# A change to a kernel

A Trainium2 kernel in raw Bass. Each change is traced through the code before it is run; then its result is given, and at the end why.

## The inputs

From the reference program:

~~~python
kernel_name = 'mk_conv_preact_d4_conv_nhwc192_1e7ddb'
~~~

The reference program's inputs, by name, type and shape:

~~~text
x: float32 [4, 64, 64, 192]
L0_conv_in_proj_weight: float32 [768, 192]
L0_conv_out_proj_weight: float32 [192, 384]
L0_conv_x_proj_weight: float32 [4, 44, 384]
L0_conv_dt_projs_weight: float32 [4, 384, 12]
L0_conv_dt_projs_bias: float32 [4, 384]
L0_conv_A_logs: float32 [1536, 16]
L0_conv_Ds: float32 [1536]
L0_conv_out_norm_weight: float32 [384]
L0_conv_out_norm_bias: float32 [384]
L1_conv_in_proj_w: float32 [768, 192]
L1_conv_conv_w: float32 [384, 1, 3, 3]
L1_conv_conv_b: float32 [384]
L1_conv_x_proj_w: float32 [4, 44, 384]
L1_conv_dt_w: float32 [4, 384, 12]
L1_conv_dt_bias: float32 [4, 384]
L1_conv_A_logs: float32 [1536, 16]
L1_conv_Ds: float32 [1536]
L1_conv_ln_w: float32 [384]
L1_conv_ln_b: float32 [384]
L1_conv_out_proj_w: float32 [192, 384]
L2_conv_in_proj_w: float32 [768, 192]
L2_conv_conv_w: float32 [384, 1, 3, 3]
L2_conv_conv_b: float32 [384]
L2_conv_x_proj_weight: float32 [4, 128, 384]
L2_conv_dt_projs_weight: float32 [4, 384, 96]
L2_conv_dt_projs_bias: float32 [4, 384]
L2_conv_A_logs: float32 [1536, 16]
L2_conv_Ds: float32 [1536]
L2_conv_ln_gamma: float32 [384]
L2_conv_ln_beta: float32 [384]
L2_conv_out_proj_w: float32 [192, 384]
L3_conv_in_proj_w: float32 [768, 192]
L3_conv_conv_w: float32 [3, 3, 1, 384]
L3_conv_conv_b: float32 [384]
L3_conv_x_proj_weight: float32 [4, 44, 384]
L3_conv_dt_projs_weight: float32 [4, 384, 12]
L3_conv_dt_projs_bias: float32 [4, 384]
L3_conv_A_logs: float32 [1536, 16]
L3_conv_Ds: float32 [1536]
L3_conv_ln_gamma: float32 [384]
L3_conv_ln_beta: float32 [384]
L3_conv_out_proj_w: float32 [192, 384]
~~~

## The kernel

This version passes the check below. Parts that the changes do not touch are left out, as marked.

~~~python
import numpy as np
import concourse.bass as bass
from concourse import mybir
from contextlib import ExitStack
F32 = mybir.dt.float32
ALU = mybir.AluOpType
ACT = mybir.ActivationFunctionType
AX = mybir.AxisListType
P = 128
IMAGES, H, W = 4, 64, 64
L = H * W
DM, DI, NS, K = 192, 384, 16, 4
GROUPS = 32
CB = 96
NCB = DM // CB
NDB = DI // P
T = 512
NCH = L // T
RW = T // W
SG = 4
NG = NS // SG
ITEMS = NG * NDB
RING = 4
TP = T + 2
PW = W + 2
TAPS = 9
PE_TAPS = 4
GN_EPS = 1e-5
LN_EPS = (1e-6, 1e-6, 1e-5, 1e-5)
RANK = (12, 12, 96)
MAX_LOG = 83.0
LN_SLACK = 2.0 ** -23
V_DTB = 0
V_D = V_DTB + K * NDB
V_ALOG = V_D + K * NDB
V_LNW = V_ALOG + K * NDB * NS
V_LNB = V_LNW + NDB
V_CB = V_LNB + NDB
V_TAP = V_CB + NDB
V_ALL = V_TAP + NDB * TAPS
def wait(eng, sem, value):
    if not (isinstance(value, int) and value <= 0):
        eng.wait_ge(sem, value)
def build(nc, x_in, ident_in, group_in, ones_in, w_in, w_out, w_xp, w_dt, vecs, out):
    ctx = ExitStack()
    with ctx:
        def sb(name, shape):
            return ctx.enter_context(nc.sbuf_tensor(name, shape, F32))
# ... lines 49 to 67 left out
        skip_w = pad[:, :, L:L + P]
        regA = sb("regA", [P, 2 * 2 * SG * T + RING * SG * TP])
        regB = sb("regB", [P, 2 * 2 * NDB * T + T + 2 * 2 * T + 2 * SG * TP])
        xT = regA[0:CB, 0:NCB * L].rearrange("p (c t) -> p c t", c=NCB)
        spare = regA[:, NCB * L:2 * NCB * L]
        bc = regA[:, 0:4 * SG * T].rearrange("p (q b n t) -> p q b n t", q=2, b=2, n=SG)
        ring = regA[:, 4 * SG * T:].rearrange("p (r n t) -> p r n t", r=RING, n=SG)
        runs = slice(1, 1 + T)
        o = 0
        dt = regB[:, o:o + 2 * NDB * T].rearrange("p (q d t) -> p q d t", q=2, d=NDB); o += 2 * NDB * T
# ... lines 78 to 95 left out
        ps = ctx.enter_context(nc.psum_tensor("ps", [P, 8, T], F32))
        xd_dram = [nc.dram_tensor(f"xd_{l}", (K, NCH, RANK[l] + 2 * NS, T), F32).ap() for l in range(3)]
        x_dram = nc.dram_tensor("x_keep", (CB, NCB, L), F32).ap()
        sems = [ctx.enter_context(nc.semaphore(f"s{i}")) for i in range(32)]
        all_sems = range(sems[0].num, sems[-1].num + 1)
        assert [s.num for s in sems] == list(all_sems)
        def image_of(ap, b):
            return ap[bass.ds(b, 1)].rearrange("o p c t -> (o p) c t")
        def chunk_stats(c, sem):
            for cb in range(NCB):
                nc.vector.bn_stats(x_stats[:, cb, bass.ds(c, 1), :].rearrange("p o s -> p (o s)"),
                                   xT[:, cb, bass.ds(c * T, T)]).then_inc(sem, 1)
        def in_order(view, k, d, n):
            at = n if k < 2 else n * -1 + (NCH - 1)
            v = view[:, d, :]
            if k % 2 == 0:
                return v[:, bass.ds(at * T, T)]
            return v.rearrange("p (h w) -> p w h", w=W)[:, bass.ds(at * RW, RW), :]
        def as_chunk(tile, k):
            return tile if k % 2 == 0 else tile.rearrange("p (w h) -> p w h", h=H)
        with nc.Block(no_gpsimd_drain=True) as block:
            loaded, = sems[:1]
            @block.sync
            def _(sp):
                sp.dma_start(ident[:], ident_in).then_inc(loaded, 16)
                sp.dma_start(group_mean[:], group_in).then_inc(loaded, 16)
                sp.dma_start(chan_mean[:], ones_in).then_inc(loaded, 16)
                sp.wait_ge(loaded, 48)
            @block.vector
            def _(dve):
                nc.vector.memset(gn_eps[:], GN_EPS)
        nc.all_engine_barrier(sems_to_clear=all_sems)
        def norm_conv(l, b):
# ... lines 129 to 133 left out
            XN_FREE, PAD_FREE = 2, 2
            CV_FREE = 2 * NDB
            DT_TAPS = TAPS - PE_TAPS
            STEP_FREE = CV_FREE * DT_TAPS
            with nc.Block(no_gpsimd_drain=True) as block:
                @block.sync
                def _(sp):
                    if l == 0:
                        for h, loaded in enumerate((x_half0, x_half1)):
                            at = slice(h * L // 2, (h + 1) * L // 2)
                            sp.dma_start(xT[:, :, at], image_of(x_in, b)[:, :, at]).then_inc(loaded, 16)
                    sp.dma_start(in_w, w_in[l]).then_inc(in_loaded, 16)
                    sp.dma_start(vec[:], vecs[l]).then_inc(w_ready, 16)
                    sp.dma_start(out_w, w_out[l]).then_inc(w_ready, 16)
                    if not last:
                        M = RANK[l] + 2 * NS
                        sp.dma_start(xp_w[:, :, :, 0:M], w_xp[l][:, 0:2]).then_inc(w_ready, 16)
                        sp.dma_start(dt_w[0:RANK[l]], w_dt[l][:, 0:2]).then_inc(w_ready, 16)
                    if l in (1, 2):
                        sp.dma_start(x_dram, xT).then_inc(x_saved, 16)
                        sp.wait_ge(x_saved, 16)
                    if l == 0:
                        sp.wait_ge(x_half0, 16)
                        sp.wait_ge(x_half1, 16)
                    sp.wait_ge(in_loaded, 16)
                    sp.wait_ge(w_ready, weights)
                @block.gpsimd
                def _(pool):
                    if conv:
                        v = pad[:].rearrange("p d (h w) -> p d h w", w=PW)
                        nc.gpsimd.memset(v[:, :, 0, :], 0.0).then_inc(border, 1)
                        nc.gpsimd.memset(v[:, :, PW - 1, :], 0.0).then_inc(border, 1)
                        nc.gpsimd.memset(v[:, :, 1:PW - 1, 0], 0.0).then_inc(border, 1)
                        nc.gpsimd.memset(v[:, :, 1:PW - 1, PW - 1], 0.0).then_inc(border, 1)
                @block.vector
                def _(dve):
                    dve.sem_inc(pad_made, PAD_FREE)
# ... lines 171 to 178 left out
                    for cb in range(NCB):
                        nc.vector.bn_aggr(gn_chan[:, cb, :],
                                          x_stats[:, cb].rearrange("p n s -> p (n s)")
                                          ).then_inc(sum_made, 1)
                    dve.wait_ge(sum_mm, 1)
                    nc.vector.tensor_scalar(gn_mean[:], ps[0:CB, 6, 0:NCB], -1.0, None,
                                            ALU.mult).then_inc(mean_made, 1)
                    dve.wait_ge(mean_made, 1)
                    nc.vector.tensor_tensor(gn_dev[:], gn_chan[:, :, 0], gn_mean[:],
                                            ALU.add).then_inc(mean_made, 1)
                    dve.wait_ge(mean_made, 2)
                    for cb in range(NCB):
                        nc.vector.scalar_tensor_tensor(
                            gn_sum[:, cb:cb + 1], gn_dev[:, cb:cb + 1], gn_dev[:, cb:cb + 1],
                            gn_chan[:, cb, 1:2], ALU.mult, ALU.add).then_inc(sq_made, 1)
                    dve.wait_ge(rstd_made, 1)
                    nc.vector.tensor_tensor(gn_bias[:], gn_mean[:], gn_rstd[:],
                                            ALU.mult).then_inc(bias_made, 1)
                    dve.wait_ge(w_ready, weights)
                    nc.vector.memset(ln_eps[:], LN_EPS[l]).then_inc(dve_own, 1)
                    dv = vec[:, V_D:V_D + K * NDB].rearrange("p (k d) -> p d k", k=K)
                    nc.vector.tensor_reduce(dsum[:], dv, AX.X, ALU.add).then_inc(dve_own, 1)
                    if last:
                        dve.wait_ge(dve_own, 2)
                        nc.vector.tensor_scalar(dsum[:], dsum[:], 1.0 / K, None, ALU.mult)
                    else:
                        al = vec[:, V_ALOG:V_ALOG + K * NDB * NS]
                        av = a_neg[:].rearrange("p k d n -> p (k d n)")
                        nc.vector.tensor_scalar(av, al, MAX_LOG, None, ALU.min).then_inc(dve_own, 1)
                    v = pad[:].rearrange("p d (h w) -> p d h w", w=PW)
                    if conv:
                        dve.wait_ge(border, 4)
                    with dve.Fori(0, NCH // 2) as j:
                        for q in range(2):
# ... lines 213 to 218 left out
                            else:
                                dst = u[:, :, bass.ds(c * T, T)]
                            nc.vector.tensor_copy(dst, src).then_inc(pad_made, 1)
                    if not last:
                        dve.wait_ge(a_made, 1)
                        nc.vector.tensor_scalar(av, av, -1.0, None, ALU.mult)
                    if not conv:
                        return
                    dve.wait_ge(pad_made, PAD_FREE + NCH)
                    with dve.Fori(0, NCH // 2) as j:
                        for q in range(2):
                            c = j * 2 + q
                            for s in range(DT_TAPS):
                                tap = PE_TAPS + s
                                for d in range(NDB):
# ... lines 234 to 241 left out
                                    else:
                                        dve.wait_ge(cv_step, STEP_FREE + c * NDB * DT_TAPS
                                                    + NDB * (s - 1) + d + 1)
                                        part = dst
                                    nc.vector.scalar_tensor_tensor(
                                        dst, src, wt, part, ALU.mult, ALU.add).then_inc(cv_step, 1)
                @block.scalar
                def _(act):
                    if conv:
                        act.sem_inc(cv_used, CV_FREE)
                    nc.scalar.preload_act_table_set("natural_log_exp_and_others")
                    act.wait_ge(var_mm, 1)
                    nc.scalar.activation(gn_rstd[:], ps[0:CB, 6, 0:NCB], ACT.Ln,
                                         bias=gn_eps[:]).then_inc(act_own, 1)
                    act.wait_ge(act_own, 1)
                    nc.scalar.activation(gn_rstd[:], gn_rstd[:], ACT.Exp,
                                         scale=-0.5).then_inc(rstd_made, 1)
                    act.wait_ge(bias_made, 1)
                    with act.Fori(0, NCH // 2) as j:
                        for q in range(2):
                            c = j * 2 + q
                            act.wait_ge(in_mm, c + 1)
                            for cb in range(NCB):
                                nc.scalar.activation(xn[:, q, cb, :], xT[:, cb, bass.ds(c * T, T)],
                                                     ACT.Identity, bias=gn_bias[:, cb:cb + 1],
                                                     scale=gn_rstd[:, cb:cb + 1]).then_inc(xn_made, 1)
                    if not last:
                        act.wait_ge(dve_own, 3)
                        av = a_neg[:].rearrange("p k d n -> p (k d n)")
                        nc.scalar.activation(av, av, ACT.Exp).then_inc(a_made, 1)
                    if not conv:
                        return
                    nc.scalar.preload_act_table_set("silu_and_others")
                    act.wait_ge(w_ready, weights)
                    for tap in range(PE_TAPS):
                        for d in range(NDB):
                            j = V_TAP + d * TAPS + tap
                            nc.scalar.activation(tap_w[:, tap, d, :], ident[:], ACT.Copy,
                                                 scale=vec[:, j:j + 1]).then_inc(tap_made, 1)
                    with act.Fori(0, NCH // 2) as j:
                        for q in range(2):
                            c = j * 2 + q
                            for d in range(NDB):
                                act.wait_ge(cv_step, STEP_FREE + c * NDB * DT_TAPS
                                            + NDB * (DT_TAPS - 1) + d + 1)
                                nc.scalar.activation(u[:, d, bass.ds(c * T, T)], cv[:, q, d, :],
                                                     ACT.Silu, bias=vec[:, V_CB + d:V_CB + d + 1]
                                                     ).then_inc(cv_used, 1)
                @block.tensor
                def _(pe):
                    pe.sem_inc(in_mm, XN_FREE)
                    pe.wait_ge(sum_made, NCB)
                    nc.tensor.matmul(ps[0:CB, 6, 0:NCB], group_mean[:], gn_chan[:, :, 0],
                                     start=True, stop=True).then_inc(sum_mm, 1)
                    pe.wait_ge(mean_made, 1)
                    pe.wait_ge(sq_made, NCB)
                    nc.tensor.matmul(ps[0:CB, 6, 0:NCB], group_mean[:], gn_sum[:],
                                     start=True, stop=True).then_inc(var_mm, 1)
                    pe.wait_ge(in_loaded, 16)
                    with pe.Fori(0, NCH // 2) as j:
                        for q in range(2):
                            c = j * 2 + q
                            pe.wait_ge(xn_made, c * NCB + NCB)
                            pe.wait_ge(pad_made, c + 1)
                            for d in range(NDB):
                                for cb in range(NCB):
                                    last_mm = nc.tensor.matmul(
                                        ps[:, 3 * q + d, :], in_w[:, cb, d * P:(d + 1) * P],
                                        xn[:, q, cb, :], start=cb == 0, stop=cb == NCB - 1)
                            last_mm.then_inc(in_mm, 1)
                    if not conv:
                        return
                    v = pad[:].rearrange("p d (h w) -> p d h w", w=PW)
                    pe.wait_ge(tap_made, PE_TAPS * NDB)
                    pe.wait_ge(border, 4)
                    pe.wait_ge(pad_made, PAD_FREE + NCH)
                    with pe.Fori(0, NCH // 2) as j:
                        for q in range(2):
                            c = j * 2 + q
                            for d in range(NDB):
                                pe.wait_ge(cv_step, c * NDB * DT_TAPS + d + 1)
                                for tap in range(PE_TAPS):
                                    last_mm = nc.tensor.matmul(
                                        ps[:, 3 * q + d, :].rearrange("p (r w) -> p r w", w=W),
                                        tap_w[:, tap, d, :],
                                        v[:, d, bass.ds(c * RW + tap // 3, RW), tap % 3:tap % 3 + W],
                                        start=tap == 0, stop=tap == PE_TAPS - 1)
                                last_mm.then_inc(cv_mm, 1)
            nc.all_engine_barrier(sems_to_clear=all_sems)
        def scan(l):
            R = RANK[l]
            M = R + 2 * NS
            (bc_q0, bc_q1, dts_loaded, padded, xd_mm, xd_copied, xd_pre, xd_stored, z_mm, z_read,
             sp_abs, sp_exp, sp_ready, sp_half, dt_made, dtu_made, b_made, a_made, scanned,
             carried, g_made, y_mm, y_kept, xw_loaded, dw_loaded) = sems[:25]
            bc_loaded = (bc_q0, bc_q1)
            Y_BANK, X_BANK = 4, 7
            PADS = 4
            PRE_FREE = 2
            COPIED = PRE_FREE + NCH
            PE_Z = 0
            ACT_SP = (3, 5, 7)
            DVE_SP = (5, 7, 9)
            POOL_SP = (None, 8, 10)
            PE_XD, ACT_XD = 5, 10
            PE_Y = 3 * NDB
            ACT_Y = (2, 3, 4)
            def chunk(k, n, half):
                return k, n, half, k * NCH + n
            def chunks(eng, step):
                for k in range(K):
                    before = chunk(k - 1, NCH - 1, NCH // 2 - 1) if k else None
                    after = chunk(k + 1, 0, 0) if k + 1 < K else None
                    step(chunk(k, 0, 0), before, chunk(k, 1, 0), 0)
                    with eng.Fori(0, NCH // 2 - 1) as j:
                        c = [chunk(k, j * 2 + i, j + i // 2) for i in range(4)]
                        step(c[1], c[0], c[2], 1)
                        step(c[2], c[1], c[3], 0)
                    step(chunk(k, NCH - 1, NCH // 2 - 1), chunk(k, NCH - 2, NCH // 2 - 1), after, 1)
            def xd_of(k, n):
                return xd_dram[l][k][bass.ds(n, 1)].rearrange("o m t -> (o m) t")
            def make_dtu(eng, c, d, par):
                k, n, _, S = c
                eng.wait_ge(dt_made, S * NDB + d + 1)
                eng.tensor_tensor(as_chunk(dtu[:, par, d, :], k), as_chunk(dt[:, par, d, :], k),
                                  in_order(u, k, d, n), ALU.mult).then_inc(dtu_made, 1)
            with nc.Block(no_gpsimd_drain=True) as block:
                @block.sync
                def _(sp):
                    def load_dts(c):
                        k, n, _, S = c
                        wait(sp, z_mm, NDB * S)
                        sp.dma_start(dts[0:R], xd_of(k, n)[0:R]).then_inc(dts_loaded, 16)
                    sp.sem_inc(xd_pre, 16 * PRE_FREE)
                    for n in range(NCH):
                        sp.wait_ge(xd_copied, PRE_FREE + n + 1)
                        sp.wait_ge(xd_pre, (PRE_FREE + n) * 16)
                        sp.dma_start(xd_of(0, n), xd_sb2[0:M, n % 2, :]).then_inc(xd_pre, 16)
                    sp.wait_ge(xd_pre, (PRE_FREE + NCH) * 16)
                    load_dts(chunk(0, 0, 0))
                    def step(this, before, after, par):
                        k, n, _, S = this
                        if isinstance(n, int) and n == 0 and 0 < k < K - 1:
                            sp.wait_ge(xd_mm, k * NCH + NCH)
                            sp.dma_start(xp_w[:, (k + 1) % 2, :, 0:M], w_xp[l][:, k + 1]
                                         ).then_inc(xw_loaded, 16)
                            sp.wait_ge(z_mm, NDB * k * NCH)
                            sp.dma_start(dt_w[0:R, (k + 1) % 2], w_dt[l][:, k + 1]
                                         ).then_inc(dw_loaded, 16)
                        if after:
                            if after[0]:
                                sp.wait_ge(xd_stored, (after[3] - NCH + 1) * 16)
                            load_dts(after)
                        for g in range(NG):
                            wait(sp, b_made, (S * NG + g - 1) * NDB)
                            wait(sp, g_made, (S * NG + g - 1) * NDB)
                            src = xd_of(k, n)[R:M].rearrange("(b g n) t -> g b n t", b=2, g=NG)[g]
                            for b in range(2):
                                sp.dma_start(bc[:, g % 2, b], src[b].partition_broadcast(P)
                                             ).then_inc(bc_loaded[g % 2], 16)
                    chunks(sp, step)
                @block.tensor
                def _(pe):
                    def project_x(k, n, bank):
                        if k > 1:
                            pe.wait_ge(xw_loaded, (k - 1) * 16)
                        for d in range(NDB):
                            mm = nc.tensor.matmul(as_chunk(ps[0:M, bank, :], k),
                                                  xp_w[:, k % 2, d, 0:M], in_order(u, k, d, n),
                                                  start=d == 0, stop=d == NDB - 1)
                        mm.then_inc(xd_mm, 1)
                    def project_dt(c, d):
                        k, n, half, S = c
                        wait(pe, z_read, (S - 1) * NDB + d + 1)
                        if d == 0:
                            if k > 1:
                                pe.wait_ge(dw_loaded, (k - 1) * 16)
                            pe.wait_ge(dts_loaded, (S + 1) * 16)
                        nc.tensor.matmul(ps[:, d, :], dt_w[0:R, k % 2, d * P:(d + 1) * P],
                                         dts[0:R], start=True, stop=True).then_inc(z_mm, 1)
                    with pe.Fori(0, NCH // 2) as j:
                        for q in range(2):
                            n = j * 2 + q
                            pe.wait_ge(xd_copied, n + 1)
                            project_x(0, n, 3 + 4 * q)
                    for d in range(NDB):
                        project_dt(chunk(0, 0, 0), d)
                    def step(this, before, after, par):
                        k, n, _, S = this
                        for i in range(ITEMS):
                            g, d = divmod(i, NDB)
                            if after and i == PE_Z:
                                for dn in range(NDB):
                                    project_dt(after, dn)
                            if i == PE_XD and k + 1 < K:
                                pe.wait_ge(xd_copied, S + COPIED)
                                project_x(k + 1, n, X_BANK)
                            if g == 0:
                                wait(pe, y_kept, (S - 1) * NDB + d + 1)
                            if i - d == PE_Y:
                                if k == 0:
                                    w, src = skip_w[:, d, :], u
                                else:
                                    w, src = ident[:], y_acc
                                    pe.wait_ge(y_kept, S * NDB)
                                nc.tensor.matmul(as_chunk(ps[:, Y_BANK + d, :], k), w,
                                                 in_order(src, k, d, n), start=False, stop=False)
                            pe.wait_ge(g_made, S * ITEMS + i + 1)
                            for s in range(SG):
                                mm = nc.tensor.matmul(ps[:, Y_BANK + d, :], ident[:],
                                                      ring[:, i % RING, s, runs],
                                                      start=g == 0 and s == 0,
                                                      stop=g == NG - 1 and s == SG - 1)
                            mm.then_inc(y_mm, 1)
                    chunks(pe, step)
                @block.scalar
                def _(act):
                    def softplus(c, d, part, par):
                        k, n, _, S = c
                        t = sp_t[:, (par + d) % 2]
                        bias = vec[:, V_DTB + k * NDB + d:V_DTB + k * NDB + d + 1]
                        z = S * NDB + d
                        if part == 0:
                            act.wait_ge(z_mm, z + 1)
                            wait(act, dt_made, z - 1)
                            if d == 0:
                                wait(act, xd_stored, ((K - 1) * NCH if k == K - 1 and not (
                                    isinstance(n, int) and n == 0) else S - 1) * 16)
                            nc.scalar.activation(t[:, 0, :], ps[:, d, :], ACT.Abs,
                                                 bias=bias).then_inc(sp_abs, 1)
                            nc.scalar.activation(dt[:, par, d, :], ps[:, d, :], ACT.Relu,
                                                 bias=bias).then_inc(z_read, 1)
                        elif part == 1:
                            act.wait_ge(sp_abs, z + 1)
                            nc.scalar.activation(t[:, 0, :], t[:, 0, :], ACT.Exp,
# ... lines 477 to 481 left out
                    def keep_last(c, i):
                        g, d = divmod(i, NDB)
                        act.wait_ge(padded, PADS + c[3] * ITEMS + i + 1)
                        nc.scalar.activation(carry[:, d, g * SG:(g + 1) * SG],
                                             ring[:, i % RING, :, T if c[0] < 2 else 1],
                                             ACT.Copy).then_inc(carried, 1)
                    def start_runs(c, i):
                        k, n, _, S = c
                        g, d = divmod(i, NDB)
                        if isinstance(n, int) and n == 0:
                            if S == 0 and i == 0:
                                act.wait_ge(padded, PADS)
                            last = decays[:, i % 2, :, 0]
                        else:
                            act.wait_ge(carried, (S - 1) * ITEMS + i + 1)
                            last = carry[:, d, g * SG:(g + 1) * SG]
                        nc.scalar.activation(ring[:, i % RING, :, 0 if k < 2 else TP - 1], last,
                                             ACT.Copy).then_inc(padded, 1)
                    def keep_y(c, d):
                        k, n, _, S = c
                        act.wait_ge(y_mm, S * ITEMS + ITEMS - NDB + d + 1)
                        nc.scalar.activation(in_order(y_acc, k, d, n),
                                             as_chunk(ps[:, Y_BANK + d, :], k),
                                             ACT.Copy).then_inc(y_kept, 1)
                    nc.scalar.preload_act_table_set("natural_log_exp_and_others")
                    act.sem_inc(xd_copied, PRE_FREE)
                    for d in range(NDB):
                        nc.scalar.activation(skip_w[:, d, :], ident[:], ACT.Copy,
                                             scale=dsum[:, d:d + 1])
                    with act.Fori(0, NCH // 2) as j:
                        for q in range(2):
                            n = j * 2 + q
                            act.wait_ge(xd_mm, n + 1)
                            act.wait_ge(xd_pre, (n + 1) * 16)
                            nc.scalar.activation(xd_sb2[0:M, q, :], ps[0:M, 3 + 4 * q, :],
                                                 ACT.Copy).then_inc(xd_copied, 1)
                    for d in range(NDB):
                        for part in range(3):
                            softplus(chunk(0, 0, 0), d, part, 0)
                    def step(this, before, after, par):
                        k, n, _, S = this
                        for i in range(ITEMS):
                            g, d = divmod(i, NDB)
                            if g == 0:
                                act.wait_ge(dt_made, S * NDB + d + 1)
                            wait(act, scanned, S * ITEMS + i - 1)
                            if i >= 2:
                                keep_last(this, i - 2)
                            elif before:
                                keep_last(before, i - 2 + ITEMS)
                            start_runs(this, i)
                            for s in range(SG):
                                nc.scalar.activation(
                                    decays[:, i % 2, s, runs], dt[:, par, d, :], ACT.Exp,
                                    scale=a_neg[:, k, d, g * SG + s:g * SG + s + 1]).then_inc(a_made, 1)
                            if before and i in ACT_Y:
                                keep_y(before, ACT_Y.index(i))
                            if after:
                                for dn, at in enumerate(ACT_SP):
                                    if i - at in range(3):
                                        softplus(after, dn, i - at, 1 - par)
                            if k + 1 < K and i == ACT_XD:
                                act.wait_ge(xd_mm, S + NCH + 1)
                                act.wait_ge(dt_made, (S + 1) * NDB + 2)
                                nc.scalar.activation(sp_t[0:M, par, 0, :], ps[0:M, X_BANK, :],
                                                     ACT.Copy).then_inc(xd_copied, 1)
                            if k + 1 < K and i == ACT_XD + 1:
                                act.wait_ge(xd_copied, S + COPIED + 1)
                                act.dma_start(xd_of(k + 1, n), sp_t[0:M, par, 0, :]).then_inc(xd_stored, 16)
                    chunks(act, step)
                    end = chunk(K - 1, NCH - 1, NCH // 2 - 1)
                    for i in (ITEMS - 2, ITEMS - 1):
                        act.wait_ge(scanned, end[3] * ITEMS + i + 1)
                        keep_last(end, i)
                    for d in range(NDB):
                        keep_y(end, d)
                @block.vector
                def _(dve):
                    def guard(c, d, par):
                        t = sp_t[:, (par + d) % 2]
                        dve.wait_ge(sp_ready, c[3] * NDB + d + 1)
                        nc.vector.scalar_tensor_tensor(t[:, 1, :], t[:, 1, :], LN_SLACK, t[:, 0, :],
                                                       ALU.add, ALU.min).then_inc(sp_half, 1)
                    def make_dt(c, d, par):
                        t = sp_t[:, (par + d) % 2]
                        dve.wait_ge(sp_half, c[3] * NDB + d + 1)
                        nc.vector.tensor_tensor(dt[:, par, d, :], t[:, 1, :], dt[:, par, d, :],
                                                ALU.add).then_inc(dt_made, 1)
                        if d == 0:
                            make_dtu(dve, c, 0, par)
                    def make_input(c, i, par):
                        g, d = divmod(i, NDB)
                        k, n, _, S = c
                        if g == 0:
                            dve.wait_ge(dtu_made, S * NDB + d + 1)
                        if d == 0:
                            dve.wait_ge(bc_loaded[g % 2], (S * 2 + g // 2 + 1) * 32)
                        wait(dve, y_mm, S * ITEMS + i - RING + 1)
                        nc.vector.tensor_tensor(
                            ring[:, i % RING, :, runs], dtu[:, par, d:d + 1, :].to_broadcast([P, SG, T]),
                            bc[:, g % 2, 0], ALU.mult).then_inc(b_made, 1)
                    for edge in (0, TP - 1):
                        nc.vector.memset(ring[:, :, :, edge], 0.0).then_inc(padded, 1)
                        nc.vector.memset(decays[:, :, :, edge], 0.0).then_inc(padded, 1)
                    for d in range(NDB):
                        guard(chunk(0, 0, 0), d, 0)
                        make_dt(chunk(0, 0, 0), d, 0)
                    make_input(chunk(0, 0, 0), 0, 0)
                    def step(this, before, after, par):
                        k, n, _, S = this
                        for i in range(ITEMS):
                            g, d = divmod(i, NDB)
                            dve.wait_ge(b_made, S * ITEMS + i + 1)
                            dve.wait_ge(padded, PADS + S * ITEMS + i + 1)
                            dve.wait_ge(a_made, (S * ITEMS + i + 1) * SG)
                            h = ring[:, i % RING].rearrange("p n t -> p (n t)")
                            decay = decays[:, i % 2].rearrange("p n t -> p (n t)")
                            if k >= 2:
                                h, decay = h[:, ::-1], decay[:, ::-1]
                            nc.vector.tensor_tensor_scan(h, decay, h, 0.0, ALU.mult,
                                                         ALU.add).then_inc(scanned, 1)
                            if i + 1 < ITEMS:
                                make_input(this, i + 1, par)
                            elif after:
                                make_input(after, 0, 1 - par)
                            if after:
                                for dn, at in enumerate(DVE_SP):
                                    if i == at:
                                        guard(after, dn, 1 - par)
                                    if i == at + 1:
                                        make_dt(after, dn, 1 - par)
                    chunks(dve, step)
                @block.gpsimd
                def _(pool):
                    for d in range(1, NDB):
                        make_dtu(pool, chunk(0, 0, 0), d, 0)
                    def step(this, before, after, par):
                        S = this[3]
                        for i in range(ITEMS):
                            g, d = divmod(i, NDB)
                            if d == 0:
                                pool.wait_ge(bc_loaded[g % 2], (S * 2 + g // 2 + 1) * 32)
                            pool.wait_ge(carried, S * ITEMS + i + 1)
                            nc.gpsimd.tensor_tensor(ring[:, i % RING, :, runs],
                                                    ring[:, i % RING, :, runs],
                                                    bc[:, g % 2, 1], ALU.mult).then_inc(g_made, 1)
                            if after and i in POOL_SP:
                                make_dtu(pool, after, POOL_SP.index(i), 1 - par)
                    chunks(pool, step)
            nc.all_engine_barrier(sems_to_clear=all_sems)
        def out_proj(l, b):
            last = l == 3
            (in_loaded, x_half0, x_half1, out_loaded, ys_half, ys_made, ss_half, ss_made,
             stats_made, x_out, xn_made, in_mm, z_made, y_made, mean_mm, yc_made, sq_made, var_mm,
             ln_made, rs_made, yn_made, aff_made, gate_made, out_mm, res_made) = sems[:25]
            XN_FREE, Z_FREE, YC_FREE, RES_FREE = 2, 2, 2, 2
            PAIRS = NCH // 2
            with nc.Block(no_gpsimd_drain=True) as block:
                @block.sync
                def _(sp):
                    if not last:
                        kept = image_of(x_in, b) if l == 0 else x_dram
                        sp.dma_start(in_w, w_in[l]).then_inc(in_loaded, 16)
                        for h, loaded in enumerate((x_half0, x_half1)):
                            at = slice(h * L // 2, (h + 1) * L // 2)
                            sp.dma_start(xT[:, :, at], kept[:, :, at]).then_inc(loaded, 16)
                        sp.dma_start(out_w, w_out[l]).then_inc(out_loaded, 16)
                        for loaded in (in_loaded, x_half0, x_half1, out_loaded):
                            sp.wait_ge(loaded, 16)
                    else:
                        sp.wait_ge(res_made, RES_FREE + NCH)
                        sp.dma_start(image_of(out, b), xT).then_inc(x_out, 16)
                        sp.wait_ge(x_out, 16)
                @block.tensor
                def _(pe):
                    pe.sem_inc(in_mm, XN_FREE)
                    if not last:
                        pe.wait_ge(in_loaded, 16)
                    with pe.Fori(0, NCH // 2) as j:
                        for q in range(2):
                            c = j * 2 + q
                            pe.wait_ge(xn_made, c * NCB + NCB)
                            pe.wait_ge(z_made, c + 1)
                            for d in range(NDB):
                                for cb in range(NCB):
                                    mm = nc.tensor.matmul(
                                        ps[:, 3 * q + d, :], in_w[:, cb, DI + d * P:DI + (d + 1) * P],
                                        xn[:, q, cb, :], start=cb == 0, stop=cb == NCB - 1)
                            mm.then_inc(in_mm, 1)
                    pe.wait_ge(z_made, Z_FREE + NCH)
                    if not last:
                        pe.wait_ge(out_loaded, 16)
                    def mean_of(c, q):
                        pe.wait_ge(yc_made, c + 1)
                        pe.wait_ge(ys_made, c + 1)
                        nc.tensor.matmul(ps[:, q, :], chan_mean[:], y_sum[:, q, :],
                                         start=True, stop=True).then_inc(mean_mm, 1)
                    pe.sem_inc(yc_made, YC_FREE)
                    def variance(p):
                        for q in range(2):
                            pe.wait_ge(ss_made, 2 * p + q + 1)
                            wait(pe, ln_made, 2 * p + q - 1)
                            nc.tensor.matmul(ps[:, 2 + q, :], chan_mean[:], sq_sum[:, q, :],
                                             start=True, stop=True).then_inc(var_mm, 1)
                    for c in range(4):
                        mean_of(c, c % 2)
                        if c == 1:
                            variance(0)
                    for p in range(PAIRS):
                        if p + 1 < PAIRS:
                            variance(p + 1)
                        for q in range(2):
                            c = 2 * p + q
                            if q == 1 and p + 2 < PAIRS:
                                mean_of(c + 3, 0)
                                mean_of(c + 4, 1)
                            if last:
                                pe.wait_ge(aff_made, c * NDB + NDB)
                            else:
                                pe.wait_ge(gate_made, c + 1)
                            pe.wait_ge(res_made, c + 1)
                            for cb in range(NCB):
                                for d in range(NDB):
                                    mm = nc.tensor.matmul(
                                        ps[0:CB, 4 + 2 * q + cb, :], out_w[:, d, cb * CB:(cb + 1) * CB],
                                        yc[:, c % 4, d, :], start=d == 0, stop=d == NDB - 1)
                            mm.then_inc(out_mm, 1)
                @block.scalar
                def _(act):
                    def normalise(c, q):
                        act.wait_ge(in_mm, c + 1)
                        for cb in range(NCB):
                            nc.scalar.activation(xn[:, q, cb, :], xT[:, cb, bass.ds(c * T, T)],
                                                 ACT.Identity, bias=gn_bias[:, cb:cb + 1],
                                                 scale=gn_rstd[:, cb:cb + 1]).then_inc(xn_made, 1)
                    def silu(c, q):
                        act.wait_ge(in_mm, XN_FREE + c + 1)
                        if last:
                            wait(act, y_made, (c - 1) * NDB)
                            dst = sq[:, q]
                        else:
                            dst = u[:, :, bass.ds(c * T, T)]
                        nc.scalar.activation(dst, ps[:, 3 * q:3 * q + NDB, :],
                                             ACT.Silu).then_inc(z_made, 1)
# ... lines 726 to 745 left out
                    def squares(p):
                        for q in range(2):
                            c = 2 * p + q
                            act.wait_ge(yc_made, YC_FREE + c + 1)
                            wait(act, ss_made, c - 1)
                            nc.scalar.activation(sq[:, q], yc[:, c % 4], ACT.Square).then_inc(sq_made, 1)
# ... lines 752 to 773 left out
                    for p in range(PAIRS - 1):
                        normalise_y(p + 1)
                        if p + 2 < PAIRS:
                            squares(p + 2)
                @block.vector
                def _(dve):
                    if last:
                        with dve.Fori(0, NCH // 2) as j:
                            for q in range(2):
                                c = j * 2 + q
                                dve.wait_ge(z_made, Z_FREE + c + 1)
                                for d in range(NDB):
                                    nc.vector.scalar_tensor_tensor(
                                        y_acc[:, d, bass.ds(c * T, T)], u[:, d, bass.ds(c * T, T)],
                                        dsum[:, d:d + 1], sq[:, q, d, :], ALU.mult,
                                        ALU.mult).then_inc(y_made, 1)
                    dve.sem_inc(res_made, RES_FREE)
                    if last:
# ... lines 792 to 795 left out
                    def sum_y(c, q):
                        y = y_acc[:, :, bass.ds(c * T, T)]
                        nc.vector.tensor_tensor(y_sum[:, q, :], y[:, 0], y[:, 1],
                                                ALU.add).then_inc(ys_half, 1)
                        dve.wait_ge(ys_half, c + 1)
                        nc.vector.tensor_tensor(y_sum[:, q, :], y_sum[:, q, :], y[:, 2],
                                                ALU.add).then_inc(ys_made, 1)
                    def centre(c, y):
                        dve.wait_ge(mean_mm, c + 1)
                        wait(dve, out_mm, c - 3)
                        nc.vector.tensor_tensor(
                            yc[:, y], y_acc[:, :, bass.ds(c * T, T)],
                            ps[:, y % 2:y % 2 + 1, :].to_broadcast([P, NDB, T]),
                            ALU.subtract).then_inc(yc_made, 1)
                    def scale_y(p):
                        for q in range(2):
                            c = 2 * p + q
                            dve.wait_ge(rs_made, c + 1)
                            nc.vector.tensor_tensor(
                                yc[:, c % 4], yc[:, c % 4], rs[:, q:q + 1, :].to_broadcast([P, NDB, T]),
                                ALU.mult).then_inc(yn_made, 1)
                    for p in range(2):
                        for c in (2 * p, 2 * p + 1):
# ... lines 819 to 822 left out
                    for p in range(PAIRS):
# ... lines 824 to 828 left out
                        for q in range(2):
                            c = 2 * p + q
                            dve.wait_ge(out_mm, c + 1)
                            xc = xT[:, :, bass.ds(c * T, T)]
                            nc.vector.tensor_tensor(xc, xc, ps[0:CB, 4 + 2 * q:6 + 2 * q, :],
                                                    ALU.add).then_inc(res_made, 1)
                            if p + 2 < PAIRS:
                                centre(c + 4, c % 4)
                            if not last:
                                dve.wait_ge(res_made, RES_FREE + c + 1)
                                chunk_stats(c, stats_made)
                @block.gpsimd
                def _(pool):
                    if not last:
                        pool.wait_ge(z_made, Z_FREE + NCH)
                    def sum_squares(p):
                        for q in range(2):
                            c = 2 * p + q
                            pool.wait_ge(sq_made, c + 1)
                            wait(pool, var_mm, c - 1)
                            nc.gpsimd.tensor_tensor(sq_sum[:, q, :], sq[:, q, 0, :], sq[:, q, 1, :],
                                                    ALU.add).then_inc(ss_half, 1)
                            pool.wait_ge(ss_half, c + 1)
                            nc.gpsimd.tensor_tensor(sq_sum[:, q, :], sq_sum[:, q, :], sq[:, q, 2, :],
                                                    ALU.add).then_inc(ss_made, 1)
                    sum_squares(0)
                    sum_squares(1)
                    def gate(p):
                        for c in (2 * p, 2 * p + 1):
                            pool.wait_ge(aff_made, c * NDB + NDB)
                            nc.gpsimd.tensor_tensor(yc[:, c % 4], yc[:, c % 4],
                                                    u[:, :, bass.ds(c * T, T)],
                                                    ALU.mult).then_inc(gate_made, 1)
                    if not last:
                        gate(0)
                    for p in range(PAIRS - 1):
                        if not last:
                            gate(p + 1)
                        if p + 2 < PAIRS:
                            sum_squares(p + 2)
# ... lines 869 to 875 left out
def _blocks(a, blocks, axis):
    s = a.shape
    a = a.reshape(s[:axis] + (blocks, s[axis] // blocks) + s[axis + 1:])
    return np.ascontiguousarray(np.moveaxis(a, axis + 1, 0))
def kernel(**inputs):
# ... lines 881 to 902 left out
        def of(key):
            return a[f"L{l}_conv_{key}"]
# ... lines 905 to 924 left out
    ap = {name: nc.dram_tensor(name + "_in", v.shape, mybir.dt.from_np(v.dtype),
                               kind="ExternalInput").ap() for name, v in arrays.items()}
    out = nc.dram_tensor("x_out", (IMAGES, CB, NCB, L), F32, kind="ExternalOutput").ap()
# ... lines 928 to 935 left out
~~~

## The check

Each version is built for the chip and then run in the instruction-level simulator with its race detector on. The run must end, and the outputs must be finite and agree with the reference within bounds. A version can fail by a data race, a semaphore race, a deadlock, NaN or inf, wrong values, a read of memory that it has not written, or a refusal by the build. The simulator fills memory that was never written with NaN and refuses most reads of bytes that still belong to an earlier tile.

## Change 1, to the kernel above

~~~diff
--- before.py
+++ after.py
@@ -342,7 +342,7 @@
             PE_Z = 0
             ACT_SP = (3, 5, 7)
             DVE_SP = (5, 7, 9)
-            POOL_SP = (None, 8, 10)
+            DVE_DTU = (0, 1, 2)
             PE_XD, ACT_XD = 5, 10
             PE_Y = 3 * NDB
             ACT_Y = (2, 3, 4)
@@ -567,8 +567,8 @@
                         dve.wait_ge(sp_half, c[3] * NDB + d + 1)
                         nc.vector.tensor_tensor(dt[:, par, d, :], t[:, 1, :], dt[:, par, d, :],
                                                 ALU.add).then_inc(dt_made, 1)
-                        if d == 0:
-                            make_dtu(dve, c, 0, par)
+                        if d in DVE_DTU:
+                            make_dtu(dve, c, d, par)
                     def make_input(c, i, par):
                         g, d = divmod(i, NDB)
                         k, n, _, S = c
@@ -580,6 +580,13 @@
                         nc.vector.tensor_tensor(
                             ring[:, i % RING, :, runs], dtu[:, par, d:d + 1, :].to_broadcast([P, SG, T]),
                             bc[:, g % 2, 0], ALU.mult).then_inc(b_made, 1)
+                    def weigh(c, i):
+                        g = i // NDB
+                        S = c[3]
+                        dve.wait_ge(bc_loaded[g % 2], (S * 2 + g // 2 + 1) * 32)
+                        dve.wait_ge(carried, S * ITEMS + i + 1)
+                        nc.vector.tensor_tensor(ring[:, i % RING, :, runs], ring[:, i % RING, :, runs],
+                                                bc[:, g % 2, 1], ALU.mult).then_inc(g_made, 1)
                     for edge in (0, TP - 1):
                         nc.vector.memset(ring[:, :, :, edge], 0.0).then_inc(padded, 1)
                         nc.vector.memset(decays[:, :, :, edge], 0.0).then_inc(padded, 1)
@@ -604,6 +611,10 @@
                                 make_input(this, i + 1, par)
                             elif after:
                                 make_input(after, 0, 1 - par)
+                            if i:
+                                weigh(this, i - 1)
+                            elif before:
+                                weigh(before, ITEMS - 1)
                             if after:
                                 for dn, at in enumerate(DVE_SP):
                                     if i == at:
@@ -611,23 +622,7 @@
                                     if i == at + 1:
                                         make_dt(after, dn, 1 - par)
                     chunks(dve, step)
-                @block.gpsimd
-                def _(pool):
-                    for d in range(1, NDB):
-                        make_dtu(pool, chunk(0, 0, 0), d, 0)
-                    def step(this, before, after, par):
-                        S = this[3]
-                        for i in range(ITEMS):
-                            g, d = divmod(i, NDB)
-                            if d == 0:
-                                pool.wait_ge(bc_loaded[g % 2], (S * 2 + g // 2 + 1) * 32)
-                            pool.wait_ge(carried, S * ITEMS + i + 1)
-                            nc.gpsimd.tensor_tensor(ring[:, i % RING, :, runs],
-                                                    ring[:, i % RING, :, runs],
-                                                    bc[:, g % 2, 1], ALU.mult).then_inc(g_made, 1)
-                            if after and i in POOL_SP:
-                                make_dtu(pool, after, POOL_SP.index(i), 1 - par)
-                    chunks(pool, step)
+                    weigh(chunk(K - 1, NCH - 1, NCH // 2 - 1), ITEMS - 1)
             nc.all_engine_barrier(sems_to_clear=all_sems)
         def out_proj(l, b):
             last = l == 3
~~~

### Trace

1. The hunks in order.
 - Constants: `POOL_SP` goes and `DVE_DTU = (0, 1, 2)` comes.
 - `make_dt`: calls `make_dtu` on the vector engine for every `d`; touches `dt`, `u`, `dtu`, `dt_made`, `dtu_made`.
 - New `weigh`: waits on `bc_loaded` and `carried`, multiplies ring slot `i % RING` in place by `bc[:, g % 2, 1]`, increments `g_made`.
 - `step`: calls `weigh(this, i - 1)`, or `weigh(before, ITEMS - 1)` at i = 0, after `make_input`.
 - The gpsimd program goes; a final `weigh(end, 11)` follows `chunks(dve, step)`.

2. Counts. `weigh` runs for items 0..10 of step S, then item 11 at i = 0 of S+1. At S = 0, `before` is None, so nothing is weighed there. The last item, S = 31, i = 11, comes from the trailing call. Total 32·12 = 384 increments in item order, so PE's `g_made, S * ITEMS + i + 1` still names item i. `make_dtu` gives three `dtu_made` increments per chunk in order d = 0, 1, 2, matching `S * NDB + d + 1`.

3. Names and operands. `before` is passed to every `step`; across a k change it is the last chunk of k−1. `POOL_SP` was used only in the removed program. `weigh` takes `[P, SG, T]` fp32 operands, all in SBUF from partition 0, so the two inputs share a quadrant. The `make_dtu` form already ran on this engine for d = 0. The setup Block here also defines only some engines.

4. Data order around `weigh(i-1)`. Are scan(i−1) and the carry read finished? It waits `carried, S * ITEMS + i`. ACT makes that increment in `keep_last(this, i - 1)` at its iteration i+1, after `wait(act, scanned, S * ITEMS + i)`, which scan(i−1) meets. Both the scan's writes and ACT's read of column T (or 1) are therefore complete. Semaphore order is used here, as the Trainium skill (VectorE) says same-engine read-after-write is not safe by issue order alone.

5. Is moving work onto one queue a cycle? At DVE iteration i, `weigh(i-1)` needs ACT to finish iteration i and start i+1. Middle trip, i = 5: weigh(4) needs ACT 5 complete. ACT 5 needs `scanned` through item 3, `padded` of its own, softplus parts for d = 0, and part 0 of d = 1 with `dt_made >= 3S'` (S' = S+1), the last of these made in the preceding step. Nothing later on DVE is wanted.

6. The tight softplus trip is i = 7: ACT's d = 2 part 0 waits `dt_made, z - 1` = 3S'+1. That comes from `make_dt(after, 0)` at DVE i = 6, ahead of weigh(6) at i = 7. Some softplus and its later lines are left out; the printed guards sit at i = 5, 7, 9, each after a `weigh` requiring the matching ACT iteration. At i = 10, ACT needs `dt_made (S+1)*3+2`; DVE supplied it at i = 8. Its `xd_mm` needs PE i = 5, hence g_made of item 4, from DVE i = 5.

7. Step boundary. weigh(10) at DVE i = 11 needs ACT step S+1, i = 0. That requires `dt_made` 3(S+1)+1 and scan(10), both earlier, and scan(11)'s own feed from ACT i = 11. weigh(before, 11) at DVE i = 0 needs ACT i = 1, which needs scan(11) of the old step and `dt_made` 3(S+1)+2: both earlier. ACT i = 0 contains no `keep_y`, since `ACT_Y = (2, 3, 4)`.

8. Ring reuse. `make_input(i+1)` waits y_mm through item i−3, and weigh(i−3) ran at DVE i−2. At i = 0, make_input(1) precedes weigh(before, 11): it needs old items through 9, weighed at old i = 10. At i = 2, make_input(3) needs old item 11, weighed at i = 0. At i = 3, make_input(4) needs y_mm(0), so PE needs `y_kept` d = 0 from ACT i = 2, which needs old item 9 only. ACT i = 4 needs old item 11, also released from DVE i = 0. Does PE stall earlier on `project_dt(after)`? Its `z_read` belongs to chunk S, long read; `dts_loaded` comes from SP's step S, reached after g_made through item 5 of the previous step. No cycle.

9. `bc` refills. Group g waits for b_made and g_made through item 3g−4. make_input(3g), the first reader, is at DVE iteration 3g−1 and weigh(3g−4) at 3g−3, so the load can always be issued. Group 0 of S+1 is wanted at i = 11 and needs item 8, weighed at i = 9. Group 1 of S+1 needs old item 11, weighed at i = 0 and wanted at i = 2. Each `bc_loaded` value is exact, since the next load into the same half waits for all its `g_made`; both 16-increments of the pair are counted in the 32.

10. Overwrites. make_input(i+1) and weigh(i−1) use slots two apart. PE reads a slot after g_made, and its reuse waits y_mm. `start_runs` writes only an edge column, outside `runs`.

11. `dtu` and `dt`. `make_dtu(after, d)` writes `dtu[1 - par]`, last read by make_input(before, 11), whose b_made the old scan(11) waited for. `make_dtu` waits `dt_made` for its own input. ACT rewrites that `dt` half two chunks on; the multiplication finished before `dtu_made`, then b_made, `scanned` and ACT's wait on it follow.

12. Opening and close. The three initial `make_dt` calls each wait sp_half and dt_made; ACT's d = 2 needs only `dt_made >= 1`. At the end, weigh(10) is released by ACT's trailing `keep_last(end, 10)` after scan(10), and the trailing weigh by `keep_last(end, 11)`. ACT's `keep_y` calls come after those, so PE can finish.

13. No fault was met. The arithmetic and item order are unchanged, so values should agree. The riskiest access is the in-place `weigh` against `keep_last` and the scan, closed by `dve.wait_ge(carried, S * ITEMS + i + 1)`; the riskiest new coupling, DVE waiting on ACT one iteration ahead, closes because the needed `dt_made` counts are produced an iteration earlier. The forecast is a pass, with a residual chance of a deadlock in left-out softplus lines.

Verdict before the run: it passes the check (chance of passing: 93 in 100).

### Result

The version passed the check. It also gave the right result on a Trainium2 chip.

## Why change 1 passed

A near version deadlocked:

~~~text
DeadlockException: Deadlock detected!
simulate(): machine quiescent with 45 timeline(s) still parked — deadlock:
  core 0 I-1373: parked on SemWait { wait: SyncWait { sync_type: semaphore, id: 120, ant_name: Some("s20"), wait_mode: sem_ge_imm, wait_value: Some(7), wait_reg: None }, receive_overhead_ns: 29 }
  core 0 I-3415: parked on SemWait { wait: SyncWait { sync_type: semaphore, id: 114, ant_name: Some("s14"), wait_mode: sem_ge_imm, wait_value: Some(4), wait_reg: None }, receive_overhead_ns: 8 }
[cut]
~~~

From that version to this one:

~~~diff
--- before.py
+++ after.py
@@ -612,5 +612,8 @@
                             elif after:
                                 make_input(after, 0, 1 - par)
-                            weigh(this, i)
+                            if i:
+                                weigh(this, i - 1)
+                            elif before:
+                                weigh(before, ITEMS - 1)
                             if after:
                                 for dn, at in enumerate(DVE_SP):
@@ -620,4 +623,5 @@
                                         make_dt(after, dn, 1 - par)
                     chunks(dve, step)
+                    weigh(chunk(K - 1, NCH - 1, NCH // 2 - 1), ITEMS - 1)
             nc.all_engine_barrier(sems_to_clear=all_sems)
         def out_proj(l, b):
~~~

The easy place to break is the loop between the vector engine and ACT over `carried` and `dt_made`. `carried` for item j comes from `keep_last(this, i - 2)` at ACT's iteration j+2, so ACT must first finish iteration j+1.

At ACT i = 7, `softplus` for d = 2 of the next chunk waits `wait(act, dt_made, z - 1)`. At S = 0, z is 5, so it needs 4. That fourth increment is `make_dt(after, 0, ...)` at vector i = 6.

The near version called `weigh(this, i)` before that call. `weigh(this, 6)` needs `carried` 7, hence ACT i = 8, hence ACT i = 7, hence the `make_dt` queued behind it. The message fits. By the order of `sems[:25]`, s20 is `g_made` and s14 is `dt_made`. The wait for 7 on s20 can only be PE's for item 6, since SP's `g_made` waits are multiples of 3. The wait for 4 on s14 is likely that softplus, as the printout is cut and names no engine.

Here `weigh(this, i - 1)` puts item 6 at i = 7, after the fourth `dt_made`. The trailing `weigh` supplies the last item. The rule, that an engine's in-order program cannot wait on something its own later instruction enables, comes from the code.

The trace in hindsight. The forecast was right. Step 6 decided it: d = 2 needs `dt_made` 3S'+1, made at vector i = 6 "ahead of weigh(6) at i=7". At S = 0 that is 4, the value in the near version's message. Steps 7 to 9 close the step boundary, ring reuse and `bc` refills; recounted, they hold. Step 6 leaned partly on softplus lines left out, and step 13 kept that doubt; the simulator pass and the right result on the chip settle it for this version.

To carry over. When work that waits on another engine moves onto a queue that also feeds that engine, find the latest instruction there that must run before the wait can be met, and check that it is issued earlier on the queue. Recheck that each time the moved call shifts by an iteration.
